# A change to a kernel

A Trainium2 kernel in raw Bass. Each change is traced through the code before it is run; then its result is given, and at the end why.

## The inputs

From the reference program:

~~~python
kernel_name = 'mk_gnn_ffn_d2_gnn_r8_821e35'
~~~

The reference program's inputs, by name, type and shape:

~~~text
x: float32 [6250, 256]
src: int32 [106250]
dst: int32 [106250]
edge_attr_64: float32 [106250, 64]
L0_gnn_W: float32 [256, 256]
L0_gnn_att_src: float32 [4, 64]
L0_gnn_att_dst: float32 [4, 64]
L0_gnn_bias: float32 [256]
L0_ffn_router_w1: float32 [256, 128]
L0_ffn_router_b1: float32 [128]
L0_ffn_router_w2: float32 [128, 6]
L0_ffn_router_b2: float32 [6]
L0_ffn_expert_w1: float32 [6, 256, 256]
L0_ffn_expert_b1: float32 [6, 256]
L0_ffn_expert_w2: float32 [6, 256, 256]
L0_ffn_expert_b2: float32 [6, 256]
L0_ffn_expert_w3: float32 [6, 256, 256]
L0_ffn_expert_b3: float32 [6, 256]
L1_gnn_W1: float32 [256, 320]
L1_gnn_W2: float32 [256, 256]
L1_gnn_att_l: float32 [1, 256]
L1_gnn_att_r: float32 [1, 256]
L1_gnn_bias: float32 [256]
L1_ffn_Wr: float32 [256, 8]
L1_ffn_br: float32 [8]
L1_ffn_W1: float32 [8, 256, 256]
L1_ffn_b1: float32 [8, 256]
L1_ffn_g1: float32 [8, 256]
L1_ffn_be1: float32 [8, 256]
L1_ffn_m1: float32 [8, 256]
L1_ffn_v1: float32 [8, 256]
L1_ffn_W2: float32 [8, 256, 256]
L1_ffn_b2: float32 [8, 256]
L1_ffn_g2: float32 [8, 256]
L1_ffn_be2: float32 [8, 256]
L1_ffn_m2: float32 [8, 256]
L1_ffn_v2: float32 [8, 256]
L1_ffn_Wo: float32 [8, 256, 256]
L1_ffn_bo: float32 [8, 256]
~~~

## The kernel

This version passes the check below. Parts that the changes do not touch are left out, as marked.

~~~python
from contextlib import ExitStack
import numpy as np
import concourse.bass as bass
from concourse import mybir
F32 = mybir.dt.float32
I32 = mybir.dt.int32
BF16 = mybir.dt.bfloat16
ALU = mybir.AluOpType
ACT = mybir.ActivationFunctionType
AX = mybir.AxisListType
P = 128
N = 6250
D = 256
TN = 125
NT = N // TN
E = 106250
EP = 125
EC = E // EP
C = 2
UE = P * C
UNITS = (E + (UE - 1) * NT) // UE
U = 8
SU = (UNITS + U - 1) // U
Q = U * C
CP = 4
V = Q // CP
# ... lines 27 to 32 stand in the diff
CUTS = (slice(0, 112), slice(112, 125))
ND = len(CUTS) * 16
MR = 6
BODIES = (SU + LAG) // RING
GT = 2
GN = GT * TN
NG = NT // GT
# ... lines 40 to 42 left out
assert UE == 1 << LOG_UE and (SU + LAG) % RING == 0 and RING * V % MR == 0 and SU * U <= KU * P and (NG + 1) % 2 == 0 and EP * EC == E
HEADS = (4, 1)
# ... lines 45 to 48 left out
XTILES = (2 * N + EXPERTS[0] * (XT - 1)) // XT
HI = XTILES * XT // P
assert HI <= P and (XTILES + 3 - 4 - 5) % 4 == 0 and NT % 4 == 2
def build(nc, a, out):
    ctx = ExitStack()
    with ctx:
        def sb(name, shape, dt=F32, scope=ctx):
            return scope.enter_context(nc.sbuf_tensor(name, shape, dt))
        sems = {}
        stage = [0]
        def S(name):
            if name not in sems:
                sems[name] = nc.alloc_semaphore(name=f"{name}_{stage[0]}")
            return sems[name]
# ... lines 63 to 67 left out
        def after(eng, name, count):
            if not isinstance(count, int) or count > 0:
                eng.wait_ge(S(name), count)
        def held(eng, name):
            eng.sem_inc(S(name), 1)
        def copy(out_, in_):
            return nc.vector.tensor_scalar(out_, in_, 1.0, None, ALU.mult)
        bank = [ctx.enter_context(nc.psum_tensor(f"bank{k}", [P, 512], F32)) for k in range(8)]
        pack_d = nc.dram_tensor("edge_pack", [EPAD, 2], I32).ap()
        dst_d = nc.dram_tensor("edge_dst", [2, EPAD], BF16).ap()
        ubase_d = nc.dram_tensor("unit_base", [KU * P], F32).ap()
        q_d = nc.dram_tensor("edge_q", [EPAD], F32).ap()
        unit_d = nc.dram_tensor("unit_table", [KU * P, 2], I32).ap()
# ... lines 81 to 83 left out
        X = sb("X", [TN, NT, D])
        ident = sb("ident", [P, P])
        iota_b = sb("iota_b", [P, P], BF16)
        nid = sb("nid", [P, NT])
        ones = sb("ones", [P, P])
        unit_i = sb("unit_i", [1, KU * P], I32)
        ubase = sb("ubase", [P, KU * P])
        unit_j = sb("unit_j", [1, KU * P], I32)
        unode = sb("unode", [P, KU * P])
# ... lines 93 to 96 left out
        fresh = sb("fresh", [P, KU * P])
        ue_bc = sb("ue_bc", [EP, AE])
# ... lines 99 to 106 left out
        def grouped(i, lag):
            return not isinstance(i, int) or lag <= i < NG + lag
        def late(i, k):
            return not isinstance(i, int) or i >= k
        def xtile(t):
            return X[:, bass.ds(t, 1), :].rearrange("p o d -> p (o d)")
        def rows(l, acc, pos_i, share, sc):
            H = HEADS[l]
            DH = D // H
            W = DH + 1
            HW = H * W
# ... lines 118 to 120 left out
            wraw = sb(p + "wraw", [P, 2, D + AE], F32, sc)
            xn = sb(p + "xn", [TN, 2, GT, D], F32, sc)
# ... lines 123 to 125 left out
            sd = sb(p + "sd", [TN, 4, GT], F32, sc)
            rs = sb(p + "rs", [TN, 4, GT], F32, sc)
            bias = sb(p + "bias", [TN, D], F32, sc)
            if l == 0:
                att = sb(p + "att", [P, 2, D], F32, sc)
# ... lines 131 to 137 stand in the diff
                lo_i = sb("lo_i", [EP, EC], I32, sc)
                hl = sb("hl", [EP, 2, EC], BF16, sc)
                base = sb("base", [P, NT], F32, sc)
# ... lines 141 to 148 stand in the diff
                int_u = sb("int_u", [P, KU], I32, sc)
                uf = sb("uf", [P, KU], F32, sc)
                tile_f = sb("tile_f", [P, NT], F32, sc)
                int_tile = sb("int_tile", [P, NT], I32, sc)
                bound = sb("bound", [P, NT], F32, sc)
                zeros = sb("zeros", [P, NT], F32, sc)
                ptr = sb("ptr", [P, NT + 1], F32, sc)
                width = sb("width", [P, NT], F32, sc)
                width_i = sb("width_i", [P, NT], I32, sc)
                nunit_i = sb("nunit_i", [P, NT], I32, sc)
                nunit = sb("nunit", [P, NT], F32, sc)
                ends = sb("ends", [P, NT], F32, sc)
                starts = sb("starts", [P, NT], F32, sc)
                off = sb("off", [P, NT], F32, sc)
                ge = sb("ge", [P, KU, NT], F32, sc)
                jf = sb("jf", [P, KU], F32, sc)
                hot = sb("hot", [P, KU, NT], F32, sc)
                sf = sb("sf", [P, KU], F32, sc)
                sf2 = sb("sf2", [P, KU], F32, sc)
                unit_t = sb("unit_t", [P, KU, 2], I32, sc)
                w1a = sb("w1a", [P, 2, AE], F32, sc)
                attl = sb("attl", [P, 2, 1], F32, sc)
                attl_b = sb("attl_b", [P, 2, EP], F32, sc)
            else:
# ... lines 173 to 175 left out
                T = sb(p + "T", [TN, 2, GT, W], F32, sc)
                yg = sb(p + "yg", [TN, 4, GT, 2, D], F32, sc)
            def run(eng, slot):
                paced(eng, slot, NG + 2, 4, 4, 3)
            with nc.Block() as block:
                @block.sync
                def _(sp):
                    def load_x(i, r):
                        for c in CUTS:
                            sp.dma_start(X[c, bass.ds(i * GT, GT), :], a["x"][bass.ds(i * GN, GN), :].rearrange("(u p) d -> p u d", p=TN)[c]).then_inc(S(p + f"x_in{r}"), 16)
                    if l == 0:
                        for c in CUTS:
                            sp.dma_start(dst_t[c, :], a["dst"].rearrange("(p c) -> p c", p=EP)[c]).then_inc(S("dst_in"), 16)
                        for i in range(4):
                            load_x(i, i)
                        for c in CUTS:
                            sp.dma_start(src_t[c, :], a["src"].rearrange("(p c) -> p c", p=EP)[c]).then_inc(S("src_in"), 16)
# ... lines 193 to 197 left out
                    sp.dma_start(bias[:, :], a[f"L{l}_gnn_bias"].rearrange("(o d) -> o d", o=1).broadcast_to([TN, D])).then_inc(S(p + "bias"), 16)
                    if l == 0:
                        sp.wait_ge(S("pads_set"), 1)
                        sp.dma_start(pack_d[E:EPAD, :].rearrange("(p c) k -> p c k", p=P), pad_pack[:, :, :]).then_inc(S("pad_out"), 16)
                        sp.dma_start(dst_d[:, E:EPAD].rearrange("k (p c) -> p k c", p=P), pad_hl[:, :, :]).then_inc(S("pad_out"), 16)
                        for k in (0, 1):
                            sp.dma_start(rows_d[k][N:N + 1, :], pad_row[:, 0:HEADS[k] * (D // HEADS[k] + 1)]).then_inc(S("pad_out"), 16)
                        sp.dma_start(q_d[E:EPAD].rearrange("(p c) -> p c", p=P), pad_q[:, :]).then_inc(S("pad_out"), 16)
                    def slot(i, r, t):
                        if l == 0 and (not isinstance(i, int) or i + 4 < NG):
                            sp.wait_ge(S(p + f"x_in{r}"), t * ND + ND)
                            held(sp, p + "x_seen")
                            load_x(i + 4, r)
                        if grouped(i, 2):
                            sp.wait_ge(S(p + "evac"), i - 1)
                            held(sp, p + "evac_seen")
                            from_ = acc[:, bass.ds((i - 2) * GT * HW, GT * HW)].rearrange("p (u w) -> p u w", u=GT) if l == 0 else T[:, r % 2, :, :]
                            for c in CUTS:
                                sp.dma_start(rows_d[l][bass.ds((i - 2) * GN, GN), :].rearrange("(u p) w -> p u w", p=TN)[c], from_[c]).then_inc(S(p + f"row_out{r % 2}"), 16)
# ... lines 217 to 222 stand in the diff
                        sp.wait_ge(S("pack_made"), 1)
# ... lines 224 to 238 stand in the diff
                    else:
                        run(sp, slot)
                    sp.wait_ge(S(p + "row_out0"), ND * ((NG + 1) // 2))
                    sp.wait_ge(S(p + "row_out1"), ND * (NG // 2))
                    held(sp, p + "rows_stored")
                @block.gpsimd
                def _(pool):
                    if l == 0:
                        nc.gpsimd.memset(ident[:, :], 0.0).then_inc(S("ident_zero"), 1)
                        nc.gpsimd.iota(int_n[:, :], pattern=[[1, P]], base=0, channel_multiplier=0)
# ... lines 249 to 254 stand in the diff
                                                base=0, pattern=[[-1, P]], channel_multiplier=1)
                        nc.gpsimd.memset(eps_ln[:, :], LN_EPS)
# ... lines 257 to 263 stand in the diff
                        nc.gpsimd.memset(pad_q[:, :], 0.0)
# ... lines 265 to 270 stand in the diff
                                pool.wait_ge(S(p + "added"), i - 3)
                            for u in range(GT):
                                for k in range(2):
                                    nc.gpsimd.indirect_dma_start(yg[:, i % 4, u, k, :], None, y_d,
                                                                 bass.IndirectOffsetOnAxis(ap=pos_i[:, i * GT + u, k:k + 1], axis=0)).then_inc(S(p + f"yg_in{i % 4}"), 16)
                @block.tensor
                def _(pe):
                    if l == 0:
                        pe.wait_ge(S("fills"), 1)
                        pe.wait_ge(S("attl_b"), 1)
# ... lines 281 to 286 stand in the diff
                            for k in range(2):
                                mm = nc.tensor.transpose(bank[k][:, o * P:(o + 1) * P], w2raw[:, o, k * P:(k + 1) * P], ident[:, :])
                        for k in range(2):
                            for o in range(2):
# ... lines 291 to 294 left out
                    def slot(i, r, t):
                        if grouped(i, 2):
                            pe.wait_ge(S(p + "xnT"), i - 1)
                            if late(i, 4):
                                pe.wait_ge(S(p + "evac"), i - 3)
                            for u in range(GT):
                                for k in range(2):
                                    mm = nc.tensor.matmul(bank[4 + r % 2 * 2 + u][0:TN, 0:NW], xnT[:, r % 2, k, u * TN:(u + 1) * TN], wext[:, k, :], start=(k == 0), stop=(k == 1))
                            mm.then_inc(S(p + "row_mm"), 1)
                        if grouped(i, 1):
                            pe.wait_ge(S(p + "xn"), i)
                            if late(i, 3):
                                pe.wait_ge(S(p + "xnT"), i - 2)
                            for u in range(GT):
# ... lines 309 to 318 stand in the diff
                        act.dma_start(wraw[:, :, 0:D], a["L0_gnn_W"].rearrange("(k p) n -> p k n", p=P)).then_inc(S(p + "w"), 16)
                        for s_, name in enumerate(("L0_gnn_att_src", "L0_gnn_att_dst")):
                            act.dma_start(att[:, s_, :], a[name].rearrange("(o h) d -> o (h d)", o=1).broadcast_to([P, D])).then_inc(S(p + "w"), 16)
                        act.dma_start(w1a[:, :, :], a["L1_gnn_W1"][:, D:D + AE].rearrange("(o p) f -> p o f", p=P)).then_inc(S("ue_in"), 16)
                        act.dma_start(attl[:, :, :], a["L1_gnn_att_l"].rearrange("z (o p) -> p o z", p=P), allow_slow_non_contiguous=True).then_inc(S("ue_in"), 16)
                        act.wait_ge(S("fills"), 1)
                        act.wait_ge(S("ue_mm"), 1)
                        nc.scalar.copy(ue_bc[:, :], bank[2][0:EP, 0:AE])
                    def slot(i, r, t):
                        if grouped(i, 2):
                            act.wait_ge(S(p + "row_mm"), i - 1)
                            if l == 1 and late(i, 4):
                                act.wait_ge(S(p + f"row_out{r % 2}"), (t * 2 + r // 2 - 1) * ND)
                            held(act, p + "mm_seen")
                            for u in range(GT):
                                to = acc[:, bass.ds(((i - 2) * GT + u) * HW, HW)] if l == 0 else T[:, r % 2, u, :]
                                nc.scalar.copy(ad[l][:, bass.ds(((i - 2) * GT + u) * H, H)], bank[4 + r % 2 * 2 + u][0:TN, HW:NW])
                                ins = nc.scalar.copy(to, bank[4 + r % 2 * 2 + u][0:TN, 0:HW])
                            ins.then_inc(S(p + "evac"), 1)
                        if grouped(i, 1):
# ... lines 339 to 342 left out
                        if grouped(i, 0):
                            act.wait_ge(S(p + "ag"), i * GT + GT)
                            nc.scalar.activation(sd[:, r, :], ag[:, r, :, 1], ACT.Sqrt, bias=eps_ln[0:TN, :]).then_inc(S(p + "sd"), 1)
                    if l == 1:
                        nc.scalar.activation(acc[:, :], ones[0:TN, 0:1].broadcast_to([TN, acc.shape[1]]), ACT.Copy, scale=0.0)
                    run(act, slot)
                @block.vector
                def _(v):
                    if l == 0:
                        v.wait_ge(S("iotas"), 1)
                        nc.vector.tensor_copy(iota_b[:, :], int_n[:, :])
                        nc.vector.tensor_copy(nid[:, :], int_nid[:, :])
                        nc.vector.tensor_copy(base[:, :], int_base[:, :]).then_inc(S("consts"), 1)
# ... lines 356 to 364 stand in the diff
                        for s_ in range(2):
                            nc.vector.tensor_tensor(prod[:, s_, :, :], wraw[:, :, 0:D], att[:, s_, :].unsqueeze(1).broadcast_to([P, 2, D]), ALU.mult).then_inc(S(p + "prod"), 1)
                        v.wait_ge(S(p + "prod"), 2)
                        pv = prod[:, :, :, :].rearrange("p s k (h d) -> p s k h d", h=H)
                        for k in range(2):
# ... lines 370 to 395 stand in the diff
                            if l == 0:
                                v.wait_ge(S(p + f"x_in{r}"), t * ND + ND)
                                held(v, p + "x_seen_v")
                            else:
                                v.wait_ge(S(p + f"yg_in{r}"), t * 64 + 64)
                                held(v, p + "yg_seen")
                                for u in range(GT):
                                    k = i * GT + u
                                    nc.vector.scalar_tensor_tensor(xtile(k), yg[:, r, u, 0, :], share[:, bass.ds(k, 1), 0:1].rearrange("p o d -> p (o d)"), xtile(k), ALU.mult, ALU.add).then_inc(S(p + "half"), 1)
                                for u in range(GT):
# ... lines 406 to 408 left out
                                    ins = nc.vector.scalar_tensor_tensor(xtile(k), yg[:, r, u, 1, :], share[:, bass.ds(k, 1), 1:2].rearrange("p o d -> p (o d)"), xtile(k), ALU.mult, ALU.add)
                                    ins.then_inc(S(p + "whole"), 1)
                        if grouped(i, 1):
                            v.wait_ge(S(p + "sd"), i)
                            nc.vector.reciprocal(rs[:, r1, :], sd[:, r1, :]).then_inc(S(p + "rs"), 1)
                        if grouped(i, 0):
                            for u in range(GT):
                                if l == 1:
                                    v.wait_ge(S(p + "whole"), i * GT + (u + 1))
# ... lines 418 to 421 left out
                        if grouped(i, 1):
# ... lines 423 to 426 left out
                            for u in range(GT):
                                ins = nc.vector.tensor_scalar(xn[:, (r - 1) % 2, u, :], xtile((i - 1) * GT + u), ag[:, r1, u, 0:1], rs[:, r1, u:u + 1], ALU.subtract, ALU.mult)
                            ins.then_inc(S(p + "xn"), 1)
                        if grouped(i, 0):
                            for u in range(GT):
# ... lines 432 to 484 stand in the diff
                        step(nc.vector.tensor_tensor(fresh[:, 1:KU * P], ubase[:, 1:KU * P], ubase[:, 0:KU * P - 1], ALU.not_equal))
                        nc.vector.tensor_scalar(fresh[:, :], fresh[:, :], -0.5, 2.0 * BIG, ALU.add, ALU.mult)
        def attention(l, acc, sc):
            H = HEADS[l]
            DH = D // H
            W = DH + 1
            HW = H * W
# ... lines 492 to 499 left out
            pack = sb(p + "pack", [P, RING, Q, 2], I32, sc)
            drow = sb(p + "drow", [2, U, UE], BF16, sc)
# ... lines 502 to 541 left out
            def hot(r, q):
# ... lines 543 to 546 left out
            def run(eng, slot):
                for i in range(SU + LAG):
                    slot(i, i % RING, i // RING)
# ... lines 550 to 557 left out
            with nc.Block() as block:
                @block.sync
                def _(sp):
                    regs = [[sp.alloc_register(f"{p}start{k}_{u}") for u in range(U)] for k in range(2)]
                    def slot(i, r, t):
# ... lines 563 to 572 left out
                        if has(i, 0):
                            sp.reg_load(regs[0], unit_i[0:1, bass.ds(i * U, U)])
                            for u in range(U):
                                s = sp.snap(regs[0][u], min_val=0, max_val=E)
                                sp.dma_start(pack[:, r, u * C:(u + 1) * C, :],
                                             pack_d[bass.ds(s, UE), :].rearrange("(p c) k -> p c k", p=P)).then_inc(S(p + f"pack_in{r}"), 16)
                            if l == 1:
                                for u in range(U):
                                    s = sp.snap(regs[0][u], min_val=0, max_val=E)
                                    sp.dma_start(qe[:, r, u * C:(u + 1) * C],
                                                 q_d[bass.ds(s, UE)].rearrange("(p c) -> p c", p=P)).then_inc(S(p + f"q_in{r}"), 16)
                        if has(i, 1):
                            sp.reg_load(regs[1], unit_i[0:1, bass.ds(i * U - U, U)])
                            for u in range(U):
# ... lines 587 to 591 left out
                                sp.dma_start(drow[:, u, :], dst_d[:, bass.ds(s, UE)]).then_inc(S(p + f"drow_in{(r - 1) % RING}"), 16)
# ... lines 593 to 595 left out
                    def slot(i, r, t):
                        if not has(i, 0):
                            return
                        pool.wait_ge(S(p + f"pack_in{r}"), filled(t, r, 0, 16 * U))
                        if isinstance(i, int) and i == RING - 1:
                            pool.wait_ge(S(p + "tab"), 6)
                        for u in range(U):
                            if late(i, RING):
                                after(pool, p + "summed", i * U - U * RING + (u + 1))
                            held(pool, p + "pool_seen")
                            for q in range(u * C, (u + 1) * C):
                                nc.gpsimd.indirect_dma_start(G[:, r, q, :], None, rows_d[l],
                                                             bass.IndirectOffsetOnAxis(ap=pack[:, r, q, 0:1], axis=0)).then_inc(S(p + f"rows_in{r}"), 16)
                    run(pool, slot)
                @block.tensor
                def _(pe):
                    def slot(i, r, t):
# ... lines 613 to 636 left out
                        if one:
# ... lines 638 to 648 left out
                            nc.tensor.transpose(rowT_ps[:, P:2 * P], dloc[:, r1, :, :].rearrange("p q h -> p (q h)"), ident[:, :]).then_inc(S(p + "rowT"), 1)
# ... lines 650 to 655 left out
                        if one:
# ... lines 657 to 659 left out
                            nc.tensor.transpose(selT_ps[:, QH:2 * QH], NEQ[:, 1:P + 1], ident[0:QH, 0:QH]).then_inc(S(p + "selT"), 1)
# ... lines 661 to 685 left out
                def _(act):
                    tile_regs = [[act.alloc_register(f"{p}atile{k}_{u}") for u in range(U)] for k in range(RING)]
                    def slot(i, r, t):
                        r1, r2 = (r - 1) % RING, (r - 2) % RING
                        one, two = has(i, 1), has(i, 2)
                        def place(v_):
# ... lines 692 to 696 left out
                            for k in range(2):
                                ins = nc.scalar.activation(mt_d[:, v_ % 2, k * C:(k + 1) * C, :],
                                                           bank[2 + v_ % 2][0:TN, k * UE:(k + 1) * UE].rearrange("p (e c) -> p c e", c=C), ACT.Abs,
                                                           bias=unode[0:TN, bass.ds(i * U - U + (2 * v_ + k), 1)])
                            ins.then_inc(S(p + "mt_abs"), 1)
                        def hit(v_):
# ... lines 703 to 707 left out
                            nc.scalar.activation(MT[:, turn(r, 1, v_), :, :], mt_d[:, v_ % 2, :, :], ACT.Relu, bias=ones[0:TN, 0:1], scale=-1.0).then_inc(S(p + "MT"), 1)
# ... lines 709 to 771 left out
                def _(v):
# ... lines 773 to 781 left out
                    if l == 0:
                        nc.vector.tensor_copy(tabf[:, :, 1, :], acc[:, :].rearrange("p (t h w) -> p t h w", h=H, w=W)[:, :, :, DH]).then_inc(S(p + "tab"), 1)
# ... lines 784 to 790 left out
                    nc.vector.tensor_tensor(tabr[:, :, :, :], tabf[:, :, :, :], tab[:, :, 0, :, :], ALU.subtract).then_inc(S(p + "tab"), 1)
# ... lines 792 to 794 left out
                    nc.vector.tensor_tensor(tab[:, :, 2, :, :], tabr[:, :, :, :], tab[:, :, 1, :, :], ALU.subtract).then_inc(S(p + "tab"), 1)
# ... lines 796 to 960 left out
        def dense_experts(acc, sc):
            NX = EXPERTS[1]
            W = D + 1
# ... lines 964 to 978 left out
            xn = sb(p + "xn", [TN, GT, D], F32, sc)
# ... lines 980 to 992 left out
            def run(eng, slot):
                paced(eng, slot, NG, 2, 4, 3)
            def follows(i):
                return not isinstance(i, int) or i + 1 < NG
            with nc.Block() as block:
# ... lines 998 to 1002 left out
                    def slot(i, r, t):
                        if late(i, 1):
                            sp.wait_ge(S(p + "group"), i)
                            held(sp, p + "group_seen")
                            for c in CUTS:
                                sp.dma_start(out_v[c, bass.ds((i - 1) * GT, GT), :], X[c, bass.ds((i - 1) * GT, GT), :]).then_inc(S("out_done"), 16)
# ... lines 1009 to 1066 left out
                    def slot(i, r, t):
                        for e in range(NX):
                            d = (e - 1) % NX
                            j = i if e else i - 1
                            if e or late(i, 1):
                                layer2(j, i * NX + e - 1, d)
                            layer1(i, r, e)
                            if e or late(i, 1):
                                layer3(j, i * NX + e - 1, d)
                            if follows(i):
                                if e == 2:
                                    turn(i + 1, 1 - r)
                                if e == 3:
                                    logits(i + 1, 1 - r)
                                if e == 5:
                                    turn_shares(i + 1, 1 - r)
                                if e == 6:
                                    last_bias(i + 1, 1 - r)
# ... lines 1085 to 1093 left out
                def _(act):
# ... lines 1095 to 1119 left out
                    def relu(q, i, n, e):
# ... lines 1121 to 1125 left out
                        for m in range(2):
                            ins = nc.scalar.activation((h1 if q == 0 else h2[:, e % 2, :, :])[:, m, :], bank[2 * q + m][:, 0:GN], ACT.Relu,
                                                       bias=bi_c[:, q, m, e:e + 1], scale=sc_c[:, q, m, e:e + 1])
                        ins.then_inc(S(p + f"h{q + 1}"), 1)
                    def slot(i, r, t):
                        if isinstance(i, int) and i == 3:
                            deviations(2, AHEAD, NG)
                        for e in range(NX):
                            if e or late(i, 1):
                                relu(1, i if e else i - 1, i * NX + e - 1, (e - 1) % NX)
                            relu(0, i, i * NX + e, e)
                            if follows(i):
                                if e == 2:
                                    turned(i + 1, 1 - r)
                                if e == 4:
                                    weigh(i + 1)
                                if e == 5:
                                    turned_shares(i + 1)
# ... lines 1144 to 1151 left out
                def _(v):
                    n = [0]
                    def step(ins):
                        n[0] += 1
                        ins.then_inc(S(p + "step"), 1)
                        v.wait_ge(S(p + "step"), n[0])
                    accv = acc.rearrange("p (t w) -> p t w", w=W)
# ... lines 1159 to 1201 left out
                    def add_bias(g):
# ... lines 1203 to 1205 left out
                        xt = X[:, bass.ds(g * GT, GT), :]
                        nc.vector.tensor_tensor(xt, xt, bank[6][0:TN, :].rearrange("p (u d) -> p u d", u=GT), ALU.add).then_inc(S(p + "b3"), 1)
                    def collect(i, r, m, e):
# ... lines 1209 to 1214 left out
                        for u in range(GT):
                            xt = xtile(i * GT + u)
# ... lines 1217 to 1259 left out
        def route(acc, wts, biases, lg, sc):
            NX = EXPERTS[0]
            H = HEADS[0]
            DH = D // H
            W = DH + 1
# ... lines 1265 to 1278 left out
            xn = sb(p + "xn", [TN, 4, GT, D], F32, sc)
            xnT = sb(p + "xnT", [P, 2, 2, GN], F32, sc)
            rhT = sb(p + "rhT", [P, 2, GN], F32, sc)
            def run(eng, slot):
                paced(eng, slot, NG + 3, 4, 4, 4)
            with nc.Block() as block:
                @block.sync
                def _(sp):
                    def slot(i, r, t):
                        if grouped(i, 1):
                            sp.wait_ge(S(p + "xn"), i)
                            held(sp, p + "xn_seen")
                            for c in CUTS:
                                sp.dma_start(xs_d[bass.ds((i - 1) * GN, GN), :].rearrange("(u p) d -> p u d", p=TN)[c], xn[c, (r - 1) % 4, :, :]).then_inc(S(p + f"xs_out{(r - 1) % 4}"), 16)
# ... lines 1293 to 1342 left out
                    def slot(i, r, t):
                        r1, r2 = (r - 1) % 2, r % 2
                        if grouped(i, 2):
                            act.wait_ge(S(p + "rh_mm"), i - 1)
                            if late(i, 4):
                                act.wait_ge(S(p + "lg_mm"), i - 3)
                            nc.scalar.activation(rhT[:, r2, :], bank[2 + r2][:, 0:GN], ACT.Relu, bias=br1[:, :]).then_inc(S(p + "rhT"), 1)
                        if grouped(i, 1):
                            act.wait_ge(S(p + "xT"), i)
                            if late(i, 3):
                                act.wait_ge(S(p + "rh_mm"), i - 2)
                            nc.scalar.copy(xnT[:, r1, :, :], bank[r1][:, :].rearrange("p (k n) -> p k n", k=2)[:, :, 0:GN]).then_inc(S(p + "xnT"), 1)
                        if grouped(i, 0):
                            act.wait_ge(S(p + "ag"), i * GT + GT)
                            nc.scalar.activation(sd[:, r, :], ag[:, r, :, 1], ACT.Sqrt, bias=eps_ln[0:TN, :]).then_inc(S(p + "sd"), 1)
                    run(act, slot)
                @block.vector
                def _(v):
                    accv = acc[:, :].rearrange("p (t w) -> p t w", w=W)
# ... lines 1362 to 1366 left out
                    def slot(i, r, t):
# ... lines 1368 to 1377 left out
                        if grouped(i, 0):
                            v.wait_ge(S(p + "y"), i * GT + GT)
                            held(v, p + "y_seen")
                            xt = X[:, bass.ds(i * GT, GT), :]
# ... lines 1382 to 1407 left out
        def sort(lg, pos_i, share, ids, tile_e, sc):
# ... lines 1409 to 1411 left out
            before = sb(p + "before", [TN, NX, NX], F32, sc)
# ... lines 1413 to 1425 left out
            whole = sb(p + "whole", [P, NX], F32, sc)
            zero = sb(p + "zero", [P, NX], F32, sc)
            ends = sb(p + "ends", [P, NX], F32, sc)
            first = sb(p + "first", [P, NX], F32, sc)
            pos = sb(p + "pos", [TN, NT, NX], F32, sc)
            part = sb(p + "part", [TN, 2, NT, NX], F32, sc)
# ... lines 1432 to 1436 left out
            xt = sb(p + "xt", [1, XTILES], F32, sc)
# ... lines 1438 to 1444 left out
            with nc.Block() as block:
                @block.gpsimd
                def _(pool):
# ... lines 1448 to 1453 left out
                    nc.gpsimd.affine_select(out=before[:, :, :], in_=before[:, :, :], compare_op=ALU.is_gt, fill=0.0, base=0,
                                            pattern=[[1, NX], [-1, NX]], channel_multiplier=0)
                    nc.gpsimd.affine_select(out=tri[:, :], in_=tri[:, :], compare_op=ALU.is_gt, fill=0.0, base=0,
                                            pattern=[[1, TN]], channel_multiplier=-1)
# ... lines 1458 to 1481 left out
                    def step(ins):
                        n[0] += 1
                        ins.then_inc(S(p + "step"), 1)
                        v.wait_ge(S(p + "step"), n[0])
# ... lines 1486 to 1545 left out
                            nc.vector.tensor_scalar(hot_hi[:, k, :], iota_b[0:TN, 0:HI], hi[:, bass.ds(j, 1)], nid[0:TN, bass.ds(t, 1)], ALU.is_equal, ALU.mult).then_inc(S(p + "hot"), 1)
# ... lines 1547 to 1551 left out
        def picked_experts(acc, wts, biases, ids, tile_e, sc):
# ... lines 1553 to 1574 left out
            def run(eng, slot):
                for i in range(XTILES + 3):
                    slot(i, i % 4, i // 4)
            def half(k, m):
                return bank[k][:, m * XT:(m + 1) * XT]
            with nc.Block() as block:
                @block.sync
                def _(sp):
                    def slot(i, r, t):
                        if not isinstance(i, int) or i < NE:
                            if late(i, ER):
                                sp.wait_ge(S(p + "q_mul"), i - ER + 1)
                            for c in CUTS:
                                sp.dma_start(ea_t[c, i % ER, :, :], ea_v[c, bass.ds(i * EB, EB), :]).then_inc(S(p + f"ea_in{i % ER}"), 16)
                        if has(i, 3):
                            sp.wait_ge(S(p + "y"), i - 2)
                            held(sp, p + "y_seen")
                            sp.dma_start(y_d[bass.ds((i - 3) * XT, XT), :].rearrange("(u p) d -> p u d", p=P), y[:, (r - 3) % 2, :, :]).then_inc(S(p + f"y_out{(r - 3) % 2}"), 16)
# ... lines 1593 to 1656 left out
                def _(act):
                    e_regs = [act.alloc_register(f"{p}act_e{k}") for k in range(4)]
                    def slot(i, r, t):
                        if has(i, 0):
                            act.reg_load(e_regs[r], tile_e[0:1, bass.ds(i, 1)])
                            act.wait_ge(S(p + "turned"), i + 1)
                            if late(i, 2):
                                act.wait_ge(S(p + "h1_mm"), i - 1)
                            nc.scalar.copy(xT[:, r % 2, :, :], bank[r % 2][:, :].rearrange("p (k n) -> p k n", k=2)).then_inc(S(p + "xT"), 1)
                        for q in range(2):
                            if has(i, q + 1):
                                e = act.snap(e_regs[(r - q - 1) % 4], min_val=0, max_val=NX - 1)
                                act.wait_ge(S(p + f"h{q + 1}_mm"), i - q)
                                if late(i, q + 3):
                                    act.wait_ge(S(p + ("h2_mm", "y_mm")[q]), i - q - 2)
                                held(act, p + "mm_seen")
                                for m in range(2):
                                    ins = nc.scalar.activation((h1, h2)[q][:, (r - q - 1) % 2, m, :], half(2 + 2 * q + (r - q - 1) % 2, m), ACT.Relu,
                                                               bias=biases[:, m, q, bass.ds(e, 1)])
                                ins.then_inc(S(p + f"h{q + 1}"), 1)
# ... lines 1677 to 1712 left out
        with ExitStack() as s0:
            acc = sb("acc0", [TN, NT * HEADS[0] * (D // HEADS[0] + 1)], F32, s0)
# ... lines 1715 to 1753 left out
~~~

## The check

Each version is built for the chip and then run in the instruction-level simulator with its race detector on. The run must end, and the outputs must be finite and agree with the reference within bounds. A version can fail by a data race, a semaphore race, a deadlock, NaN or inf, wrong values, a read of memory that it has not written, or a refusal by the build. The simulator fills memory that was never written with NaN and refuses most reads of bytes that still belong to an earlier tile.

## Change 1, to the kernel above

~~~diff
--- before.py
+++ after.py
@@ -27,6 +27,7 @@
 LOG_UE = 8
 EPAD = E + UE
 KU = 4
+SHIFT = 16384
 AE = 64
 RING = 3
 LAG = 5
@@ -131,7 +132,7 @@
                 prod = sb(p + "prod", [P, 2, 2, D], F32, sc)
                 src_t = sb("src_t", [EP, EC], I32, sc)
                 dst_t = sb("dst_t", [EP, EC], I32, sc)
-                dstf = sb("dstf", [EP, EC], F32, sc)
+                dstz = sb("dstz", [EP, EC], F32, sc)
                 pack_t = sb("pack_t", [EP, EC, 2], I32, sc)
                 pad_pack = sb("pad_pack", [P, C, 2], I32, sc)
                 pad_hl = sb("pad_hl", [P, 2, C], BF16, sc)
@@ -141,8 +142,14 @@
                 ub = sb("ub", [P, KU], F32, sc)
                 pad_q = sb("pad_q", [P, C], F32, sc)
                 pad_row = sb("pad_row", [1, HW], F32, sc)
-                below = sb("below", [EP, EC], F32, sc)
-                cnt = sb("cnt", [EP, NT + 1], F32, sc)
+                below = sb("below", [NT, EC], F32, sc)
+                int_col = sb("int_col", [P, 1], I32, sc)
+                col = sb("col", [P, 1], F32, sc)
+                whole = sb("whole", [EP, NT], F32, sc)
+                whole_n = sb("whole_n", [EP, NT], F32, sc)
+                torn = sb("torn", [EP, NT], F32, sc)
+                part = sb("part", [NT, 2], F32, sc)
+                part_d = sb("part_d", [NT, NT], F32, sc)
                 int_n = sb("int_n", [P, P], I32, sc)
                 int_nid = sb("int_nid", [P, NT], I32, sc)
                 int_base = sb("int_base", [P, NT], I32, sc)
@@ -217,6 +224,9 @@
                     if l == 0:
                         for i in range(4):
                             slot(i, i, 0)
+                        sp.wait_ge(S("units_made"), 1)
+                        sp.dma_start(unit_d.rearrange("(p k) t -> p k t", p=P), unit_t[:, :, :]).then_inc(S("unit_out"), 16)
+                        sp.dma_start(ubase_d.rearrange("(p k) -> p k", p=P), ub[:, :]).then_inc(S("unit_out"), 16)
                         with sp.Fori(0, (NG - 9) // 4) as it:
                             for r in range(4):
                                 slot(it * 4 + (4 + r), r, it + 1)
@@ -224,15 +234,12 @@
                         for c in CUTS:
                             sp.dma_start(pack_d[0:E, :].rearrange("(p c) k -> p c k", p=EP)[c], pack_t[c, :, :]).then_inc(S("pack_out"), 16)
                             sp.dma_start(dst_d[:, 0:E].rearrange("k (p c) -> p k c", p=EP)[c], hl[c, :, :]).then_inc(S("pack_out"), 16)
-                        for i in range(NG - 5, NG + 2):
-                            slot(i, i % 4, i // 4)
-                        sp.wait_ge(S("units_made"), 1)
-                        sp.dma_start(unit_d.rearrange("(p k) t -> p k t", p=P), unit_t[:, :, :]).then_inc(S("unit_out"), 16)
-                        sp.dma_start(ubase_d.rearrange("(p k) -> p k", p=P), ub[:, :]).then_inc(S("unit_out"), 16)
                         sp.wait_ge(S("unit_out"), 32)
                         sp.dma_start(ubase[:, :], ubase_d.rearrange("(o u) -> o u", o=1).broadcast_to([P, KU * P])).then_inc(S("ubase_in"), 16)
                         sp.dma_start(unit_j[:, :], unit_d.rearrange("(o u) t -> o u t", o=1)[:, :, 1], allow_slow_non_contiguous=True).then_inc(S("unit_in"), 16)
                         sp.dma_start(unit_i[:, :], unit_d.rearrange("(o u) t -> o u t", o=1)[:, :, 0], allow_slow_non_contiguous=True).then_inc(S("unit_in"), 16)
+                        for i in range(NG - 5, NG + 2):
+                            slot(i, i % 4, i // 4)
                         sp.wait_ge(S("pad_out"), 80)
                         sp.wait_ge(S("pack_out"), 2 * ND)
                         sp.wait_ge(S("unit_in"), 32)
@@ -249,6 +256,7 @@
                         nc.gpsimd.iota(int_nid[:, :], pattern=[[TN, NT]], base=0, channel_multiplier=1)
                         nc.gpsimd.iota(int_base[:, :], pattern=[[TN, NT]], base=0, channel_multiplier=0)
                         nc.gpsimd.iota(int_tile[:, :], pattern=[[1, NT]], base=0, channel_multiplier=0)
+                        nc.gpsimd.iota(int_col[:, :], pattern=[[0, 1]], base=TN - SHIFT, channel_multiplier=TN)
                         nc.gpsimd.iota(int_u[:, :], pattern=[[1, KU]], base=0, channel_multiplier=KU).then_inc(S("iotas"), 1)
                         pool.wait_ge(S("ident_zero"), 1)
                         nc.gpsimd.affine_select(out=ident[:, :], in_=ident[:, :], compare_op=ALU.not_equal, fill=1.0,
@@ -257,7 +265,7 @@
                         nc.gpsimd.memset(eps_bn[:, :], BN_EPS)
                         nc.gpsimd.memset(ones[:, :], 1.0)
                         nc.gpsimd.memset(zeros[:, :], 0.0)
-                        nc.gpsimd.memset(cnt[:, :], 0.0).then_inc(S("fills"), 1)
+                        nc.gpsimd.memset(ptr[:, 0:1], 0.0).then_inc(S("fills"), 1)
                         nc.gpsimd.memset(pad_hl[:, 0, :], -1.0)
                         nc.gpsimd.memset(pad_hl[:, 1, :], 0.0)
                         nc.gpsimd.memset(ones_bf[:, :], 1.0)
@@ -265,6 +273,14 @@
                         nc.gpsimd.memset(pad_row[:, :], 0.0)
                         nc.gpsimd.memset(pad_pack[:, :, 0:1], N)
                         nc.gpsimd.memset(pad_pack[:, :, 1:2].bitcast(F32), -1.0).then_inc(S("pads_set"), 1)
+                        pool.wait_ge(S(p + "bias"), 16)
+                        def slot(i, r, t):
+                            if grouped(i, 1):
+                                pool.wait_ge(S(p + "xn"), i)
+                                held(pool, p + "xn_seen_pool")
+                                xt = X[:, bass.ds((i - 1) * GT, GT), :]
+                                nc.gpsimd.tensor_tensor(xt, xt, bias[:, :].unsqueeze(1).broadcast_to([TN, GT, D]), ALU.add).then_inc(S(p + "shifted"), 1)
+                        run(pool, slot)
                     else:
                         for i in range(NG):
                             if i >= 4:
@@ -281,6 +297,9 @@
                         for o in range(2):
                             mm = nc.tensor.matmul(bank[2][0:EP, 0:AE], attl_b[:, o, :], w1a[:, o, :], start=(o == 0), stop=(o == 1))
                         mm.then_inc(S("ue_mm"), 1)
+                        pe.wait_ge(S("torn"), 1)
+                        nc.tensor.matmul(bank[3][0:NT, :], torn[:, :], dstz[:, 0:512], start=True, stop=True)
+                        nc.tensor.matmul(bank[2][0:NT, P:P + EC - 512], torn[:, :], dstz[:, 512:EC], start=True, stop=True).then_inc(S("row_picked"), 1)
                     else:
                         pe.wait_ge(S(p + "w"), 64)
                         for o in range(2):
@@ -309,10 +328,11 @@
                                 for k in range(2):
                                     mm = nc.tensor.transpose(bank[(r - 1) % 2][:, k * 256 + u * TN:k * 256 + (u + 1) * TN], xn[:, (r - 1) % 2, u, k * P:(k + 1) * P], ident[0:TN, 0:TN])
                             mm.then_inc(S(p + "xT"), 1)
+                        if l == 0 and isinstance(i, int) and i == 1:
+                            pe.wait_ge(S("part_d"), 1)
+                            nc.tensor.matmul(bank[2][:, AE:AE + NT], ones[0:EP, :], whole_n[:, :], start=True, stop=False)
+                            nc.tensor.matmul(bank[2][:, AE:AE + NT], ones[0:NT, :], part_d[:, :], start=False, stop=True).then_inc(S("ptr_mm"), 1)
                     run(pe, slot)
-                    if l == 0:
-                        pe.wait_ge(S("counted"), NT)
-                        nc.tensor.matmul(bank[3][:, 0:NT + 1], ones[0:EP, :], cnt[:, :], start=True, stop=True).then_inc(S("ptr_mm"), 1)
                 @block.scalar
                 def _(act):
                     if l == 0:
@@ -356,9 +376,18 @@
                         nc.vector.tensor_copy(uf[:, :], int_u[:, :])
                         nc.vector.tensor_copy(tile_f[:, :], int_tile[:, :])
                         v.wait_ge(S("consts"), 1)
-                        nc.vector.tensor_scalar(bound[:, :], base[:, :], float(TN), None, ALU.add).then_inc(S("bound"), 1)
+                        nc.vector.tensor_scalar(bound[:, :], base[:, :], float(TN - SHIFT), None, ALU.add).then_inc(S("bound"), 1)
+                        nc.vector.tensor_copy(col[:, :], int_col[:, :]).then_inc(S("bound"), 1)
                         v.wait_ge(S("ue_in"), 32)
                         nc.vector.tensor_copy(attl_b[:, :, :], attl[:, :, :].broadcast_to([P, 2, EP])).then_inc(S("attl_b"), 1)
+                        v.wait_ge(S("dst_in"), ND)
+                        nc.vector.tensor_scalar(dstz[:, :], dst_t[:, :], float(-SHIFT), None, ALU.add).then_inc(S("dstz"), 1)
+                        v.wait_ge(S("bound"), 2)
+                        v.wait_ge(S("dstz"), 1)
+                        nc.vector.tensor_scalar(whole[:, :], bound[0:EP, :], dstz[:, EC - 1:EC], None, ALU.is_gt).then_inc(S("whole"), 1)
+                        v.wait_ge(S("whole"), 1)
+                        nc.vector.scalar_tensor_tensor(torn[:, :], bound[0:EP, :], dstz[:, 0:1], whole[:, :], ALU.is_gt, ALU.subtract).then_inc(S("torn"), 1)
+                        nc.vector.tensor_scalar(whole_n[:, :], whole[:, :], float(EC), None, ALU.mult).then_inc(S("whole"), 1)
                         v.wait_ge(S(p + "w"), 48)
                         nc.vector.tensor_copy(wext[:, :, 0:HW].rearrange("p k (h w) -> p k h w", h=H)[:, :, :, 0:DH],
                                               wraw[:, :, 0:D].rearrange("p k (h d) -> p k h d", h=H))
@@ -370,26 +399,51 @@
                             nc.vector.tensor_reduce(wext[:, k, 0:HW].rearrange("p (h w) -> p h w", h=H)[:, :, DH], pv[:, 0, k, :, :], AX.X, ALU.add)
                             ins = nc.vector.tensor_reduce(wext[:, k, HW:NW], pv[:, 1, k, :, :], AX.X, ALU.add)
                         ins.then_inc(S(p + "wext"), 1)
-                        v.wait_ge(S("dst_in"), ND)
-                        nc.vector.tensor_copy(dstf[:, :], dst_t[:, :]).then_inc(S("dstf"), 1)
-                        v.wait_ge(S("bound"), 1)
-                        v.wait_ge(S("fills"), 1)
-                        v.wait_ge(S("dstf"), 1)
                     else:
                         v.wait_ge(S(p + "w2T"), 1)
                         for k in range(2):
                             nc.vector.tensor_copy(wext[:, k, 0:D], bank[k][:, 0:D])
                             nc.vector.tensor_copy(wext[:, k, D:D + 1], bank[2 + k][:, 0:1])
                         nc.vector.tensor_copy(wext[:, :, D + 1:D + 2], attr[:, :, :]).then_inc(S(p + "wext"), 1)
-                    v.wait_ge(S(p + "bias"), 16)
-                    def count(t):
-                        if isinstance(t, int) and t == 0:
-                            pass
-                        else:
-                            v.wait_ge(S("counted"), t)
-                            held(v, "count_seen")
-                        nc.vector.tensor_scalar(below[:, :], dstf[:, :], bound[0:EP, bass.ds(t, 1)], 0.0, ALU.is_lt, ALU.add,
-                                                accum_out=cnt[:, bass.ds(t + 1, 1)]).then_inc(S("counted"), 1)
+                    if l == 1:
+                        v.wait_ge(S(p + "bias"), 16)
+                    n = [0]
+                    def step(ins):
+                        n[0] += 1
+                        ins.then_inc(S("unit_step"), 1)
+                        v.wait_ge(S("unit_step"), n[0])
+                    def torn_rows():
+                        v.wait_ge(S("row_picked"), 1)
+                        nc.vector.tensor_scalar(below[:, 0:512], bank[3][0:NT, :], col[0:NT, :], 0.0, ALU.is_lt, ALU.add, accum_out=part[:, 0:1])
+                        step(nc.vector.tensor_scalar(below[:, 512:EC], bank[2][0:NT, P:P + EC - 512], col[0:NT, :], 0.0, ALU.is_lt, ALU.add, accum_out=part[:, 1:2]))
+                        step(nc.vector.tensor_tensor(part[:, 0:1], part[:, 0:1], part[:, 1:2], ALU.add))
+                        v.wait_ge(S("fills"), 1)
+                        v.wait_ge(S("whole"), 2)
+                        nc.vector.tensor_scalar(part_d[:, :], ident[0:NT, 0:NT], part[:, 0:1], None, ALU.mult).then_inc(S("part_d"), 1)
+                    def tile_units():
+                        v.wait_ge(S("ptr_mm"), 1)
+                        step(nc.vector.tensor_copy(ptr[:, 1:NT + 1], bank[2][:, AE:AE + NT]))
+                        step(nc.vector.tensor_tensor(width[:, :], ptr[:, 1:NT + 1], ptr[:, 0:NT], ALU.subtract))
+                        step(nc.vector.tensor_scalar(width_i[:, :], width[:, :], float(UE - 1), None, ALU.add))
+                        step(nc.vector.tensor_scalar(nunit_i[:, :], width_i[:, :], LOG_UE, None, ALU.arith_shift_right))
+                        step(nc.vector.tensor_copy(nunit[:, :], nunit_i[:, :]))
+                        step(nc.vector.tensor_tensor_scan(ends[:, :], nunit[:, :], zeros[:, :], 0.0, ALU.add, ALU.add))
+                        step(nc.vector.tensor_tensor(starts[:, :], ends[:, :], nunit[:, :], ALU.subtract))
+                        step(nc.vector.scalar_tensor_tensor(off[:, :], starts[:, :], -float(UE), ptr[:, 0:NT], ALU.mult, ALU.add))
+                    def unit_table():
+                        step(nc.vector.tensor_tensor(ge[:, :, :], uf[:, :].unsqueeze(2).broadcast_to([P, KU, NT]),
+                                                     ends[:, :].unsqueeze(1).broadcast_to([P, KU, NT]), ALU.is_ge))
+                        step(nc.vector.tensor_reduce(jf[:, :], ge[:, :, :], AX.X, ALU.add))
+                        step(nc.vector.tensor_scalar(jf[:, :], jf[:, :], float(NT - 1), None, ALU.min))
+                        step(nc.vector.tensor_tensor(hot[:, :, :], jf[:, :].unsqueeze(2).broadcast_to([P, KU, NT]),
+                                                     tile_f[:, :].unsqueeze(1).broadcast_to([P, KU, NT]), ALU.is_equal))
+                        step(nc.vector.tensor_tensor(hot[:, :, :], hot[:, :, :], off[:, :].unsqueeze(1).broadcast_to([P, KU, NT]), ALU.mult))
+                        step(nc.vector.tensor_reduce(sf[:, :], hot[:, :, :], AX.X, ALU.add))
+                        step(nc.vector.scalar_tensor_tensor(sf2[:, :], uf[:, :], float(UE), sf[:, :], ALU.mult, ALU.add))
+                        step(nc.vector.tensor_scalar(sf2[:, :], sf2[:, :], float(E), None, ALU.min))
+                        nc.vector.tensor_scalar(ub[:, :], jf[:, :], float(TN), None, ALU.mult)
+                        nc.vector.tensor_copy(unit_t[:, :, 0], sf2[:, :])
+                        nc.vector.tensor_copy(unit_t[:, :, 1], jf[:, :]).then_inc(S("units_made"), 1)
                     def slot(i, r, t):
                         r1 = (r - 1) % 4
                         if grouped(i, 0):
@@ -432,53 +486,27 @@
                                 v.wait_ge(S(p + "st"), i * GT + (u + 1))
                                 held(v, p + "st_seen")
                                 nc.vector.bn_aggr(ag[:, r, u, :], st[:, r, u, :]).then_inc(S(p + "ag"), 1)
-                        if grouped(i, 1):
+                        if l == 1 and grouped(i, 1):
                             v.wait_ge(S(p + "xn"), i)
                             held(v, p + "xn_seen")
                             xt = X[:, bass.ds((i - 1) * GT, GT), :]
                             nc.vector.tensor_tensor(xt, xt, bias[:, :].unsqueeze(1).broadcast_to([TN, GT, D]), ALU.add)
-                        if l == 0 and grouped(i, 0):
-                            for u in range(GT):
-                                count(i * GT + u)
+                        if l == 0 and isinstance(i, int) and i == 0:
+                            torn_rows()
+                        if l == 0 and isinstance(i, int) and i == 1:
+                            tile_units()
+                        if l == 0 and isinstance(i, int) and i == 2:
+                            unit_table()
                         if l == 0 and isinstance(i, int) and i == 3:
                             v.wait_ge(S("src_in"), ND)
                             nc.vector.tensor_copy(pack_t[:, :, 0], src_t[:, :])
-                            nc.vector.tensor_copy(pack_t[:, :, 1].bitcast(F32), dstf[:, :])
+                            nc.vector.tensor_copy(pack_t[:, :, 1].bitcast(F32), dst_t[:, :])
                             nc.vector.tensor_scalar(lo_i[:, :], dst_t[:, :], P - 1, None, ALU.bitwise_and).then_inc(S("lo"), 1)
                             v.wait_ge(S("lo"), 1)
                             nc.vector.tensor_copy(hl[:, 1, :], lo_i[:, :])
                             nc.vector.tensor_tensor(hl[:, 0, :], dst_t[:, :], lo_i[:, :], ALU.subtract).then_inc(S("pack_made"), 1)
                     run(v, slot)
                     if l == 0:
-                        n = [0]
-                        def step(ins):
-                            n[0] += 1
-                            ins.then_inc(S("unit_step"), 1)
-                            v.wait_ge(S("unit_step"), n[0])
-                        v.wait_ge(S("ptr_mm"), 1)
-                        step(nc.vector.tensor_copy(ptr[:, :], bank[3][:, 0:NT + 1]))
-                        step(nc.vector.tensor_tensor(width[:, :], ptr[:, 1:NT + 1], ptr[:, 0:NT], ALU.subtract))
-                        step(nc.vector.tensor_scalar(width_i[:, :], width[:, :], float(UE - 1), None, ALU.add))
-                        step(nc.vector.tensor_scalar(nunit_i[:, :], width_i[:, :], LOG_UE, None, ALU.arith_shift_right))
-                        step(nc.vector.tensor_copy(nunit[:, :], nunit_i[:, :]))
-                        step(nc.vector.tensor_tensor_scan(ends[:, :], nunit[:, :], zeros[:, :], 0.0, ALU.add, ALU.add))
-                        step(nc.vector.tensor_tensor(starts[:, :], ends[:, :], nunit[:, :], ALU.subtract))
-                        step(nc.vector.scalar_tensor_tensor(off[:, :], starts[:, :], -float(UE), ptr[:, 0:NT], ALU.mult, ALU.add))
-                        step(nc.vector.tensor_tensor(ge[:, :, :], uf[:, :].unsqueeze(2).broadcast_to([P, KU, NT]),
-                                                     ends[:, :].unsqueeze(1).broadcast_to([P, KU, NT]), ALU.is_ge))
-                        step(nc.vector.tensor_reduce(jf[:, :], ge[:, :, :], AX.X, ALU.add))
-                        step(nc.vector.tensor_scalar(jf[:, :], jf[:, :], float(NT - 1), None, ALU.min))
-                        step(nc.vector.tensor_tensor(hot[:, :, :], jf[:, :].unsqueeze(2).broadcast_to([P, KU, NT]),
-                                                     tile_f[:, :].unsqueeze(1).broadcast_to([P, KU, NT]), ALU.is_equal))
-                        step(nc.vector.tensor_tensor(hot[:, :, :], hot[:, :, :], off[:, :].unsqueeze(1).broadcast_to([P, KU, NT]), ALU.mult))
-                        step(nc.vector.tensor_reduce(sf[:, :], hot[:, :, :], AX.X, ALU.add))
-                        step(nc.vector.scalar_tensor_tensor(sf2[:, :], uf[:, :], float(UE), sf[:, :], ALU.mult, ALU.add))
-                        step(nc.vector.tensor_scalar(sf2[:, :], sf2[:, :], float(E), None, ALU.min))
-                        nc.vector.tensor_scalar(ub[:, :], jf[:, :], float(TN), None, ALU.mult)
-                        nc.vector.tensor_copy(unit_t[:, :, 0], sf2[:, :])
-                        nc.vector.tensor_copy(unit_t[:, :, 1], jf[:, :]).then_inc(S("units_made"), 1)
-                        accv = acc[:, :].rearrange("p (t w) -> p t w", w=W)
-                        v.wait_ge(S(p + "evac"), NG)
                         v.wait_ge(S("ubase_in"), 16)
                         nc.vector.tensor_scalar(unode[:, :], ubase[:, :], nid[:, 0:1], -1.0, ALU.add, ALU.mult)
                         nc.vector.memset(fresh[:, 0:1], 1.0)
~~~

### Trace

1. Hunks in order.
- `SHIFT = 16384` is new; `dstf` is renamed `dstz`.
- `cnt` goes; `below` becomes [50, 850]; `int_col`, `col`, `whole`, `whole_n`, `torn`, `part`, `part_d` are new.
- sync: the unit table stores move after slot 3; the read-back moves before slots 20..26.
- gpsimd: an `int_col` iota, a `ptr[:, 0:1]` memset, and a slot loop that adds `bias` into X (semaphores `xn`, `shifted`).
- tensor: two row-picking matmuls into bank 3 and bank 2 columns 128..465; `ptr_mm` goes to bank 2 columns 64..113 in slot 1.
- vector: `dstz`/`whole`/`torn` come before the weights; `count` goes; `torn_rows`, `tile_units`, `unit_table` run in slots 0, 1, 2; the `evac` wait and `accv` go.

2. Is the new arithmetic the old count? EC = 850, NT = 50. `bound[t]` = 125(t+1) - 16384 and `dstz` = dst - 16384. `whole[p,t]` is 1 when the last edge of row p lies below the bound, which with sorted dst means all 850 do. `torn` = (bound > first) - whole. With sorted rows at most one row has first < bound <= last, so each column of `torn` holds at most a single 1. The old pointer scheme needed the same sorting, since each unit reads a contiguous run from `ptr`.

3. A tile without a torn row picks all zeros. `col[t]` = 125(t+1) - 16384 is at most -10134, so 0 `is_lt` col is false and the part is 0. That explains the shift. With a torn row, the matmul yields 1 times an integer below 2^15. Then `ptr[t+1]` = 850 * (whole rows) + part[t], at most 106250. `part_d` is the diagonal of part, so `ones[0:NT,:]` against it puts part[t] in column t on all 128 partitions. Values agree with the old count.

4. Shapes: lhsT `torn` [125,50] with `dstz[:, 0:512]` gives [50,512], exactly one bank. The remainder is 338 columns, 128..465, inside bank 2. `ptr_mm` takes K=125, then K=50, into [128,50]. `start=True` then `start=False` forms one group on bank 2. The Trainium skill's PSUM page says the first matmul clears bits, not data, over the bank, and no other group is open then. Each vector read takes only one tensor from PSUM.

5. First writes. `int_col` precedes the `iotas` increment that vector waits for. `ptr[:, 0:1]`, `zeros` and `ident` lie under `fills`, waited for in `torn_rows` before `part_d`. `whole_n` is under `whole` 2, waited for before `part_d` increments, so the tensor engine's wait on `part_d` covers it. `dstz` is waited for before `torn` is made, so `pe.wait_ge(S("torn"), 1)` covers both operands. `bound` reaches 2 from two vector instructions, and the wait asks for 2. The first half of `part` has no increment of its own, but it precedes the second half on the strict FIFO vector queue, and a step wait follows both.

6. Does bank 2 clash? `ue_mm` leaves `bank[2][0:EP, 0:AE]`, read by `nc.scalar.copy(ue_bc...)`, which increments nothing printed. The tensor engine then waits only for `torn`, which comes from vector, not scalar. So no printed wait orders the copy before the write of columns 128..465, or before the vector read of them in slot 0. The bytes are disjoint: 0..63 against 128..465. The skill's PSUM page counts same-bank, same-quadrant accesses in the same cycle as a collision even at disjoint columns.

7. How likely is that overlap? Scalar copies as soon as `fills` and `ue_mm` are in: two 64-column matmuls after `attl_b`. After `attl_b`, vector must still wait for dst, convert 850 elements, then run `whole` and `torn` with waits between them; the tensor engine then streams 512 columns into bank 3 before touching bank 2. The 64-column copy would normally be over. This stays a residual risk if order is demanded per bank rather than per byte.

8. `ptr_mm` on bank 2: it follows `xn` 1, which needs `sd` 1, which scalar issues after its copy, so that access is ordered. Vector's bank 2 reads in `torn_rows` finish before `part_d`, so they are ordered too. Vector reads columns 64..113 after `ptr_mm`, and later printed tensor writes in the slots go to banks 0, 1 and 4..7.

9. Can the new waits lock? Vector slot 0 publishes `ag`, then waits for `row_picked`, issued by the tensor engine before its loop, after its waits for `fills`, `attl_b` and `torn`. Vector slot 1 publishes `xn` 1 and `ag` 4 before `tile_units` waits for `ptr_mm`. Tensor slot 1 transposes on `xn` 1, then waits for `part_d` from vector slot 0. Slot 2 needs `sd` 2, from scalar slot 1, which needs `xT` 1 and `ag` 4, both available. No cycle.

10. Sync: slots 0..3 need `evac` 1 and 2 at most and load groups 4..7. `units_made` comes from vector slot 2, which uses group 2. The Fori covers 4..19 (four trips of four). `pack_made` comes from vector slot 3 and `unit_out` 32 from the two stores. Groups up to 23 are requested by then; group 24 is requested in slot 20, after waits that do not depend on it. The table is read back only after both stores complete.

11. Pool bias: slot i waits for `xn` >= i and adds into X groups i-1. First trip i=1 touches tiles 0..1; i=12 touches 22..23; i=25 touches 48..49. 27 slots split 4 + 20 + 3, so loop values 4..23 are all valid for `grouped(i, 1)`. Vector's statistics and normalising reads precede the `xn` increment, and the group's load was waited for by vector. `bias` is waited for at 16, issued by sync before it waits for `pads_set`, which the pool has already given. All operands are fp32 SBUF.

12. Removed waits. The vector wait on `xn` guarded its in-place add, now on pool. `ag` is re-read one slot later under `sd`, which scalar gives only after `ag`, so that read stays ordered. `count` and its waits guarded `below` and `cnt`. The `evac` NG wait guarded nothing left in this block; sync's row stores still need `evac` 25. `accv` has no printed user. `shifted` is never waited for; the next reader of X is in a later Block.

13. `pack_t[:, :, 1]` now converts `dst_t` directly, giving the old unshifted values. SBUF changes by under 1 KiB.

14. Weighing: no certain fault was found. The riskiest new access is the bank 2 row pick beside scalar's `ue_bc` copy; the bytes are kept apart by `P:P + EC - 512`, and timing by the `torn` wait and the bank 3 matmul, though not by a semaphore. Forecast: it should pass, with a PSUM bank race the main alternative.

Verdict before the run: it passes the check (chance of passing: 66 in 100).

### Result

The version failed with a data race.

~~~text
PsumBankConflict: PSUM bank conflict (core 0): Activation READ(bank2) and the earlier PE WRITE(bank2) both use PSUM bank 2, partitions 0-31, and nothing orders them: the earlier instruction is PE instruction #4 and engine Activation is only synchronized with PE instructions through #2.
Prior Instruction I-514 :  PE Matmult out=[dt.float32@bank2_set+128:[[512, 50], [1, 338]]] in=[dt.float32@dstz_set+512:[[850, 125], [1, 338]], dt.float32@torn_set:[[50, 125], [1, 50]]] start_tensor_calc=True stop_tensor_calc=True tile_size=(128, 64) tile_position=(0, 0)  update:S[row_picked_0]++1
Current Instruction I-655 : ACT TensorCopy wait:S[ue_mm_0]>=1 out=[dt.float32@ue_bc_set:[[64, 125], [1, 64]]] in=[dt.float32@bank2_set:[[512, 125], [1, 64]]] 
~~~

## Trying a fix

Step 6 found this fault: I-655 is the `ue_bc` copy from bank 2, and PE instruction #4, I-514, is the 338-column row pick. Waiting on `ue_mm` covers PE only through #2. A completion increment on the copy, awaited before I-514, supplies the missing order.

~~~diff
--- before.py
+++ after.py
@@ -300,4 +300,5 @@
                         pe.wait_ge(S("torn"), 1)
                         nc.tensor.matmul(bank[3][0:NT, :], torn[:, :], dstz[:, 0:512], start=True, stop=True)
+                        pe.wait_ge(S("ue_out"), 1)
                         nc.tensor.matmul(bank[2][0:NT, P:P + EC - 512], torn[:, :], dstz[:, 512:EC], start=True, stop=True).then_inc(S("row_picked"), 1)
                     else:
@@ -344,5 +345,5 @@
                         act.wait_ge(S("fills"), 1)
                         act.wait_ge(S("ue_mm"), 1)
-                        nc.scalar.copy(ue_bc[:, :], bank[2][0:EP, 0:AE])
+                        nc.scalar.copy(ue_bc[:, :], bank[2][0:EP, 0:AE]).then_inc(S("ue_out"), 1)
                     def slot(i, r, t):
                         if grouped(i, 2):
~~~

The tensor engine can write columns 128..465 only after the scalar copy has completed, and vector reads them after `row_picked`, so both accesses become ordered. The copy needs only `fills` and `ue_mm`, both available before the new wait, so no cycle arises. One semaphore is added. The remaining risk is a second fault that this race hid, in the pool additions, the moved table stores or left-out lines; the printed waits give no sign of one. Chance of passing: 82 in 100.

The patched version passed the check.

The pass bears out the cause: with `ue_out` awaited, the bank 2 pair is ordered and no second fault shows, though the patched version was not run on a chip. The patch cures the fault and keeps the whole change. It gives up only the freedom of the second row pick, and of tensor work queued behind it, to run beside the copy; the bank 3 pick stays ahead of the wait. The waits and increments of the change all stand.

## Why change 1 failed

The rule that decides the case, in the message and on the Trainium skill's PSUM page, goes by bank and 32-partition quadrant, not by byte. Before the change no wait was needed here: in the printed lines of this block for layer 0, the tensor engine wrote bank 2 only with the `ue_mm` pair, and the pointer matmul used `bank[3]`.

A run on a chip could go wrong: the page measures a TensorE write against a ScalarE read, disjoint columns included, as `PSUM_COLLISION` with wrong data, if the two overlap in time. Whether they overlap here is not run.

The trace in hindsight. Step 6 found the exact pair and quoted the rule that disjoint columns collide. Step 7 then dismissed it: "The 64-column copy would normally be over." That put a guess at durations in place of an order. The check asks whether anything orders the two, and step 6 had already shown that no printed wait does, so the pair was unordered whichever of the two ran first. That is a failure under this check, not "a residual risk". Step 14 repeated the error by relying on disjoint bytes and on timing while granting that no semaphore stood between them.

Step 8's claim for `ptr_mm` holds against the scalar copy, as `sd` 1 follows it on scalar's strict FIFO queue; the patched version leaves that matmul in bank 2 and passes. Nothing in the results contradicts the arithmetic of steps 2 to 4 or the deadlock check of steps 9 and 10.

To carry over. When a change puts a new matmul output into a PSUM bank that another engine also reads or writes, look for waits that order the two accesses, per bank and quadrant, either directly or through a chain over other engines as in step 8; disjoint columns or a likely time gap do not order them.
